# A change to a kernel

A Trainium2 kernel in raw Bass. Each change is traced through the code before it is run; then its result is given, and at the end why.

## The inputs

The reference program's inputs, by name, type and shape:

~~~text
x: float32 [2, 1024, 256]
ctx_1024: float32 [2, 64, 256]
mask_BxS2_bf1: bool [2, 64]
mask_SxS2_bk1: bool [1024, 64]
mask_BxSxS2_ik1: int32 [2, 1024, 64]
g_xattn: float32 [4]
g_ffn: float32 [4]
L0_xattn_Wq: float32 [256, 256]
L0_xattn_bq: float32 [256]
L0_xattn_Wk: float32 [256, 256]
L0_xattn_bk: float32 [256]
L0_xattn_Wv: float32 [256, 256]
L0_xattn_bv: float32 [256]
L0_xattn_Wo: float32 [256, 256]
L0_xattn_bo: float32 [256]
L0_xattn_gamma: float32 [256]
L0_xattn_beta: float32 [256]
L0_ffn_Wr: float32 [256, 8]
L0_ffn_br: float32 [8]
L0_ffn_W1: float32 [8, 256, 1024]
L0_ffn_b1: float32 [8, 1024]
L0_ffn_W2: float32 [8, 1024, 256]
L0_ffn_b2: float32 [8, 256]
L1_xattn_Wq: float32 [256, 256]
L1_xattn_bq: float32 [256]
L1_xattn_Wk: float32 [256, 256]
L1_xattn_bk: float32 [256]
L1_xattn_Wv: float32 [256, 256]
L1_xattn_bv: float32 [256]
L1_xattn_Wo: float32 [256, 256]
L1_xattn_bo: float32 [256]
L1_ffn_Wg: float32 [8, 256, 1024]
L1_ffn_Wu: float32 [8, 256, 1024]
L1_ffn_Wd: float32 [8, 1024, 256]
L2_xattn_Wq: float32 [256, 256]
L2_xattn_Wk: float32 [256, 256]
L2_xattn_Wv: float32 [256, 256]
L2_xattn_wq_h: float32 [256, 16]
L2_xattn_bq_h: float32 [16]
L2_xattn_wk_h: float32 [256, 16]
L2_xattn_bk_h: float32 [16]
L2_xattn_wv_h: float32 [256, 16]
L2_xattn_bv_h: float32 [16]
L2_xattn_Wo: float32 [256, 256]
L2_ffn_router_w: float32 [8, 256]
L2_ffn_w1: float32 [8, 256, 1024]
L2_ffn_b1: float32 [8, 1024]
L2_ffn_w2: float32 [8, 1024, 256]
L2_ffn_b2: float32 [8, 256]
L3_xattn_wq_kernel: float32 [256, 256]
L3_xattn_wq_bias: float32 [256]
L3_xattn_wk_kernel: float32 [256, 256]
L3_xattn_wk_bias: float32 [256]
L3_xattn_wv_kernel: float32 [256, 256]
L3_xattn_wv_bias: float32 [256]
L3_xattn_wo_kernel: float32 [256, 256]
L3_xattn_wo_bias: float32 [256]
L3_ffn_gate_w: float32 [256, 8]
L3_ffn_gate_b: float32 [8]
L3_ffn_w1: float32 [8, 256, 1024]
L3_ffn_b1: float32 [8, 1024]
L3_ffn_w2: float32 [8, 1024, 256]
L3_ffn_b2: float32 [8, 256]
~~~

## The kernel

This version passes the check below. Parts that the changes do not touch are left out, as marked.

~~~python
from contextlib import ExitStack
import numpy as np
import concourse.bass as bass
from concourse import mybir
ALU = mybir.AluOpType
ACT = mybir.ActivationFunctionType
AX = mybir.AxisListType
F32 = mybir.dt.float32
F32R = mybir.dt.float32r
BF16 = mybir.dt.bfloat16
U8 = mybir.dt.uint8
I32 = mybir.dt.int32
U32 = mybir.dt.uint32
P = 128
B, SEQ, D = 2, 1024, 256
S2 = 64
T = B * SEQ
NT = T // P
TB = NT // B
KD = D // P
GROUP = 4
GT = GROUP * P
NG = NT // GROUP
H, HD = 16, 16
HC = P // HD
# ... lines 26 to 31 stand in the diff
FC = F // P
LN_EPS = 1e-5
BIG = 3.0e38
MASKED = {1: -10000.0, 2: -1.0e9, 3: -1.0e9}
FH = 4
QUARTER = F // 4
UNITS = 4 * E
PAIRED = 2 * GT
# ... lines 40 to 48 left out
CAP = {0: 256, 2: 384, 3: 320}
ITEMS = {0: T // 256 + E - 1, 2: E, 3: E}
IR = {0: 256, 2: 384, 3: 384}
TOPK = {0: 1, 2: 1, 3: 2}
LOW_ON_VECTOR = {0: True, 2: True, 3: True}
# ... lines 54 to 58 left out
def build(nc, a, out, subs):
    with ExitStack() as ctx:
        def sb(name, shape, dt=F32, stack=ctx):
            return stack.enter_context(nc.sbuf_tensor(name, shape, dt))
        def sem(name):
            return ctx.enter_context(nc.semaphore(name))
        xs = sb("xs", [P, NT, D])
        lnx = sb("lnx", [P, NT, D])
        xT = sb("xT", [P, KD, T])
        ident = sb("ident", [P, P])
# ... lines 69 to 83 left out
        mask8 = sb("mask8", [P, TB, S2], U8)
        wat = sb("wat", [P, 4, KD, D])
        wraw = sb("wraw", [P, 4, PIECE])
        wsplit = sb("wsplit", [P, 16 * PIECE], F32R)
# ... lines 88 to 94 stand in the diff
        tri = sb("tri", [P, P], BF16)
        ones_b = sb("ones_b", [P, P], BF16)
        mask_b = sb("mask_b", [P, NT, E], BF16)
        desc = sb("desc", [P, E])
        first_row = sb("first_row", [P, E])
        r_p, r_e, r_key, r_oh1, r_oh2, r_keep, r_pos = (
            sb(n, [P, NT, E]) for n in ("r_p", "r_e", "r_key", "r_oh1", "r_oh2", "r_keep", "r_pos"))
        r_grid = sb("r_grid", [P, NT, E])
        r_count, r_items, r_upto = (sb(n, [P, E]) for n in ("r_count", "r_items", "r_upto"))
        steps = sb("steps", [P, E])
# ... lines 105 to 118 left out
        xflat = xT[:, :, :].rearrange("p k t -> p (k t)")
# ... lines 120 to 155 left out
        with ExitStack() as a0_mem:
# ... lines 157 to 166 left out
            q_pos = asb("q_pos", [P, 2, KD, GT])
            q_neg = asb("q_neg", [P, 2, KD, GT])
            q_den = asb("q_den", [P, 2, KD, GT])
            q_inv = asb("q_inv", [P, 2, KD, GT])
            q_o = asb("q_o", [P, KD, GT])
# ... lines 172 to 178 stand in the diff
        pair_up = [[pair_w[:, z, h, 0:UP_COLS].rearrange("p (o m w) -> p o m w", o=7, m=2) for h in range(2)] for z in range(2)]
        pair_down = [[pair_w[:, z, h, UP_COLS:W_COLS].rearrange("p (i d) -> p i d", i=2) for h in range(2)] for z in range(2)]
        pair_x_rest = wsplit[:, 4 * W_COLS:4 * W_COLS + 6 * PAIRED].rearrange("p (h o t) -> p h o t", h=2, o=3)
# ... lines 182 to 190 left out
        in_ctx, in_gate = sem("in_ctx"), sem("in_gate")
        in_x = [sem(f"in_x{g}") for g in range(NG)]
        in_wat, in_bias, in_mask = sem("in_wat"), sem("in_bias"), sem("in_mask")
        const_done, gates_done = sem("const_done"), sem("gates_done")
        ctx_tr, ctxT_done = sem("ctx_tr"), sem("ctxT_done")
        bn_done, var_done, std_done, ln_done = sem("bn_done"), sem("var_done"), sem("std_done"), sem("ln_done")
        tr_done, xt_done, xl_done = sem("tr_done"), sem("xt_done"), sem("xl_done")
        x_done, link_s, out_done = sem("x_done"), sem("link_s"), sem("out_done")
        a0_kv, a0_kmin, a0_kexp, a0_k, a0_kvcopy = (
            sem(f"a0_{n}") for n in ("kv", "kmin", "kexp", "k", "kvcopy"))
        a0_q, a0_r, a0_add, a0_den, a0_t, a0_num, a0_o, a0_proj, a0_res, a0_beta, a0_xb, a0_gam, std_ln = (
            sem(f"a0_{n}") for n in
            ("q", "r", "add", "den", "t", "num", "o", "proj", "res", "beta", "xb", "gam", "ln"))
        w_in = [sem(f"w_in{q}") for q in range(4)]
        w_hi, w_lo = sem("w_hi"), sem("w_lo")
        f_up, f_hi, f_lo, f_used, f_back = (sem(f"f_{n}") for n in ("up", "hi", "lo", "used", "back"))
        p_raw = [sem("p_raw0"), sem("p_raw1")]
        p_wsum, p_whi, p_wup, p_wdown = (sem(f"p_{n}") for n in ("wsum", "whi", "wup", "wdown"))
        p_xsum, p_xhi, p_xlo = (sem(f"p_{n}") for n in ("xsum", "xhi", "xlo"))
        p_early, p_up, p_copy, p_sum, p_act, p_h, p_hi, p_lo, p_down, p_y = (
            sem(f"p_{n}") for n in ("early", "up", "copy", "sum", "act", "h", "hi", "lo", "down", "y"))
        m_kv, m_kt, m_kblk, m_q, m_qt, m_s, m_min, m_max, m_sub, m_exp = (
            sem(f"m_{n}") for n in ("kv", "kt", "kblk", "q", "qt", "s", "min", "max", "sub", "exp"))
        m_ptr, m_pta, m_ptd, m_av, m_rs, m_oh, m_otr, m_ot, m_proj, m_bo = (
            sem(f"m_{n}") for n in ("ptr", "pta", "ptd", "av", "rs", "oh", "otr", "ot", "proj", "bo"))
# ... lines 216 to 221 stand in the diff
        m_act, y_half = sem("m_act"), sem("y_half")
        x_in = [sem("x_in0"), sem("x_in1")]
        y_st = [sem("y_st0"), sem("y_st1")]
        fetched = [sem(f"fetched{g}") for g in range(NG)]
        a2_w, a2_wc, a2_kv, a2_kvb, a2_mask, a2_pool, in_a2 = (sem(f"a2_{n}") for n in ("w", "wc", "kv", "kvb", "mask", "pool", "in"))
        a2_q, a2_qc, a2_s, a2_min, a2_max, a2_sub, a2_exp, a2_ptr, a2_pt, a2_av, a2_rs, a2_oh, a2_tr, a2_ot, a2_proj = (
            sem(f"a2_{n}") for n in ("q", "qc", "s", "min", "max", "sub", "exp", "ptr", "pt", "av", "rs", "oh", "tr", "ot", "proj"))
# ... lines 229 to 232 left out
        def x_block(kj, tp):
            k, j = int(kj[0]) - 1, int(kj[1]) - 1
            return xT[:, k, (2 * tp + j) * GT:(2 * tp + j + 1) * GT]
        def x_operand(half, op, tp):
            o, cols = X_OPS[op], slice(tp * GT, (tp + 1) * GT)
            if o < 4:
                return (xTh, xTl)[half][:, o // 2, o % 2 * PAIRED + tp * GT:o % 2 * PAIRED + (tp + 1) * GT]
# ... lines 240 to 247 left out
        LOGIT_BANK = {1: 2, 5: 4, 7: 4}
# ... lines 249 to 265 left out
        MOE = [l for l in (0, 2, 3) if f"ffn{l}" in subs]
        FETCHED, MC, ROW_MOVES, HOT = {}, {}, {}, {}
        for l in MOE:
            before = [b for b in MOE if b < l]
# ... lines 270 to 278 left out
        def _(sp):
            def load_x(g):
                sp.dma_start(xs[:, g * GROUP:(g + 1) * GROUP, :], x_dram[:, g * GROUP:(g + 1) * GROUP, :]).then_inc(in_x[g], 16)
            load_x(0)
            sp.dma_start(ctx_sb[:, :], a["ctx_1024"].rearrange("b s d -> (b s) d")).then_inc(in_ctx, 16)
            sp.dma_start(gates_raw[:, 0:4], row(a["g_xattn"], 4)).then_inc(in_gate, 16)
# ... lines 285 to 292 stand in the diff
                sp.dma_start(rb[:, 3, :], row(a["L3_ffn_gate_b"], E)).then_inc(in_moe, 16)
            def zero_outputs():
                sp.wait_ge(zeroed, 1)
                for l in (2, 3):
# ... lines 297 to 299 left out
            def expert_weights(layer, e, u, pieces=range(4)):
                w1, w2 = a[f"L{layer}_w1"], a[f"L{layer}_w2"]
                for q in pieces:
# ... lines 303 to 313 left out
            def moe(layer):
                items, tiles = ITEMS[layer], IR[layer] // P
                def expert_of(e):
                    return sp.value_load(item_expert[0:1, bass.ds(e, 1)], min_val=0, max_val=E - 1) if layer == 0 else e
# ... lines 318 to 353 left out
            def stream_ffn1():
# ... lines 355 to 366 left out
                with sp.Fori(1, E) as e:
# ... lines 368 to 411 left out
        def _(pool):
            pool.memset(ident[:, :], 0.0).then_inc(const_done, 1)
# ... lines 414 to 419 left out
            pool.affine_select(out=ident[:, :], in_=ident[:, :], compare_op=ALU.not_equal, fill=1.0,
                               base=0, pattern=[[-1, P]], channel_multiplier=1).then_inc(const_done, 1)
            pool.affine_select(out=hmask[:, :], in_=hmask[:, :], compare_op=ALU.is_ge, fill=0.0,
                               base=0, pattern=[[-HD, HC]], channel_multiplier=1).then_inc(const_done, 1)
# ... lines 424 to 429 stand in the diff
            pool.iota(first_row[:, :], pattern=[[SLOTS, E]], base=-1, channel_multiplier=0, allow_small_or_imprecise_dtypes=True).then_inc(const_done, 1)
            pool.iota(steps[:, :], pattern=[[IR[0], E]], base=0, channel_multiplier=0, allow_small_or_imprecise_dtypes=True).then_inc(const_done, 1)
            pool.iota(item_no[:, :], pattern=[[1, NT]], base=0, channel_multiplier=0, allow_small_or_imprecise_dtypes=True).then_inc(const_done, 1)
# ... lines 433 to 438 left out
            pool.affine_select(out=tri[:, :], in_=tri[:, :], compare_op=ALU.is_ge, fill=0.0,
# ... lines 440 to 525 left out
            def moe(layer):
                name = f"ffn{layer}"
                nth, items, tiles, on_pool = MOE.index(layer), ITEMS[layer], IR[layer] // P, not LOW_ON_VECTOR[layer]
# ... lines 529 to 550 left out
                pool.wait_ge(ln_kept, 16 * NG * (nth + 1))
                pool.wait_ge(r_idx, nth + 1)
# ... lines 553 to 588 left out
        def _(pe):
            def mm(out_, lhsT, rhs, start, stop):
                return pe.matmul(out_, lhsT, rhs, start=start, stop=stop)
            filler = ident[:, :].bitcast(BF16)
            def fill(bank, count):
                for _ in range(count):
                    pe.matmul(ps[:, bank, 0:2 * P], filler[:, 0:P], filler, start=True, stop=True)
            def turn_norm(n, wide=False, after=None):
                for g in range(NG):
                    pe.wait_ge(ln_done, NT * n + GROUP * (g + 1))
                    if g >= 2 and not wide:
                        pe.wait_ge(xt_done, NG * n + g - 1)
                    for t in range(GROUP):
                        for k in range(KD):
                            last = pe.transpose(ps[:, (g if wide else g % 2) * 2 + k, t * P:(t + 1) * P],
                                                lnx[:, g * GROUP + t, k * P:(k + 1) * P], ident[:, :])
                    last.then_inc(tr_done, 1)
                    if after and g >= 1:
                        after(g - 1)
                if after:
                    after(NG - 1)
            def turn_group(n, g):
                bank = TURN_BANK[n][g]
                pe.wait_ge(ln_done, NT * n + GROUP * (g + 1))
                if g >= 2:
                    pe.wait_ge(xt_done, NG * n + g - 1)
                for t in range(GROUP):
                    for k in range(KD):
                        last = pe.transpose(ps[:, bank + k, t * P:(t + 1) * P],
                                            lnx[:, g * GROUP + t, k * P:(k + 1) * P], ident[:, :])
                last.then_inc(tr_done, 1)
            def logits_group(layer, n, g):
# ... lines 621 to 633 stand in the diff
                last = pe.transpose(ps[:, 7, k * P:(k + 1) * P], ctx_sb[:, k * P:(k + 1) * P], ident[:, :])
            last.then_inc(ctx_tr, 1)
            fill(6, 28)
            def attn0():
                def turn(g):
                    pe.wait_ge(ln_done, GROUP * (g + 1))
                    if g >= 2:
                        pe.wait_ge(xt_done, g - 1)
                    for t in range(GROUP):
                        for k in range(KD):
                            last = pe.transpose(ps[:, 2 + g % 2 * 2 + k, t * P:(t + 1) * P],
                                                lnx[:, g * GROUP + t, k * P:(k + 1) * P], ident[:, :])
                    last.then_inc(tr_done, 1)
                def query(s):
                    pe.wait_ge(xt_done, s + 1)
                    if s > 0:
                        pe.wait_ge(a0_r, 5 * s - 1)
                    blk = slice(s * GT, (s + 1) * GT)
                    for c in range(KD):
                        for k in range(KD):
                            last = mm(ps[:, c, :], wat[:, 0, k, c * P:(c + 1) * P], xT[:, k, blk], k == 0, k == KD - 1)
                    last.then_inc(a0_q, 1)
                def numerator(s):
                    b = s * B // NG
                    pe.wait_ge(a0_add, s + 1)
                    for c in range(KD):
                        for k in range(KD):
                            last = mm(ps[:, 2 + c, :], kv0[:, 1 - b, k, c * P:(c + 1) * P], q_pos[:, s % 2, k, :], k == 0, k == KD - 1)
                    last.then_inc(a0_num, 1)
                def project(s):
                    pe.wait_ge(a0_o, s + 1)
                    if s > 0:
                        pe.wait_ge(a0_res, GROUP * s)
                    for t in range(GROUP):
                        o = ps[:, 4 + t // 2, (t % 2) * D:(t % 2 + 1) * D]
                        mm(o, ident[:, :], brow0[:, 2, :], True, False)
                        for c in range(KD):
                            last = mm(o, q_o[:, c, t * P:(t + 1) * P], wat[:, 3, c, :], False, c == KD - 1)
# ... lines 672 to 677 left out
                for i in (0, 1):
                    for k in range(KD):
                        last = mm(ps[:, 6, i * D:(i + 1) * D], ctxT[:, k, :], wat[:, 1 + i, k, :], k == 0, k == KD - 1)
# ... lines 681 to 683 left out
                fill(7, 16)
                pe.wait_ge(a0_k, 2)
                for b in range(B):
                    r = slice(b * S2, (b + 1) * S2)
                    for k in range(KD):
                        mm(ps[:, 7 - b, k * D:(k + 1) * D], k0[r, k * P:(k + 1) * P], v0[r, :], True, True)
                pe.wait_ge(xt_done, NG)
                for b in range(B):
                    r = slice(b * S2, (b + 1) * S2)
                    for k in range(KD):
                        last = mm(ps[:, 4 + b, k:k + 1], k0[r, k * P:(k + 1) * P], ones[r, :], True, True)
# ... lines 695 to 698 left out
                for s in range(NG):
# ... lines 700 to 702 left out
                    fill(7, 22)
                    project(s)
                for g in range(NG):
                    if g >= 2:
# ... lines 707 to 714 stand in the diff
                pe.wait_ge(in_wat, 64 * WAT[layer])
                pe.wait_ge(m_tab, 5 * (m + 1))
                for c in range(KD):
                    for k in range(KD):
                        mm(ps[:, 4, c * P:(c + 1) * P], wat[:, 1, k, c * P:(c + 1) * P], ctxT[:, k, :], k == 0, k == KD - 1)
                for b in range(B):
                    for k in range(KD):
                        last = mm(ps[:, 5, b * D:(b + 1) * D], ctxD[:, k, b, :, :], wat[:, 2, k, :], k == 0, k == KD - 1)
                last.then_inc(m_kv, 1)
                pe.wait_ge(x_done, NT * n - 4)
                fill(0, 30)
# ... lines 726 to 731 left out
                def query(i):
                    for c in range(KD):
                        for k in range(KD):
                            last = mm(ps[:, 0, c * P:(c + 1) * P], wat[:, 0, k, c * P:(c + 1) * P], xT[:, k, bass.ts(i, P)], k == 0, k == KD - 1)
                    last.then_inc(m_q, 1)
                def scores(i, first=False):
# ... lines 738 to 740 left out
                    for c in range(KD):
                        for r in range(STRIPS):
                            d = slice(r * SP_ROWS, (r + 1) * SP_ROWS)
                            last = mm(ps[:, 1 + r, c * D:(c + 1) * D], qt[d, 0, c, :],
# ... lines 745 to 747 left out
                def turn_probs(i, j):
                    pe.wait_ge(m_exp, base + i + 1)
                    for q in range(PAIRS):
                        last = pe.transpose(ps[:, 3 + q // 4, (q % 4) * P:(q % 4 + 1) * P], sc[:, j, 2 * q:2 * q + 2, :], ident[:, :])
                    last.then_inc(m_ptr, 1)
                def values(i):
                    pe.wait_ge(m_pta, base + i + 1)
                    pe.wait_ge(m_ptd, base + i + 1)
                    for q in range(PAIRS):
                        r, c = q // (KD * SP_PAIRS), q // SP_PAIRS % KD
                        v = c * (PAIRS // KD) + r * SP_PAIRS + q % SP_PAIRS
                        last = mm(ps[:, 5, v * VC:(v + 1) * VC], pt[:, q, :], vblk[:, i // TB, v, :], True, True)
                    last.then_inc(m_av, 1)
                def turn_heads(i):
                    pe.wait_ge(m_oh, base + i + 1)
                    for c in range(KD):
                        last = pe.transpose(ps[:, 6, c * P:(c + 1) * P], oh[:, c * P:(c + 1) * P], ident[:, :])
                    last.then_inc(m_otr, 1)
                def output(i):
# ... lines 767 to 769 left out
                    for c in range(KD):
                        last = mm(ps[:, 7, 0:D], ot[:, c, :], wat[:, 3, c, :], c == 0, c == KD - 1)
                    last.then_inc(m_proj, 1)
                def step(i, j, first=False, ahead=True):
                    if ahead:
                        query(i + 2)
                    else:
                        fill(0, 6)
                    turn_probs(i, j)
                    if not ahead:
                        fill(0, 6)
# ... lines 781 to 787 left out
                pe.wait_ge(xt_done, NG * n + 1)
# ... lines 789 to 794 left out
                pe.wait_ge(xt_done, NG * (n + 1))
                fill(7, 32)
# ... lines 797 to 801 left out
                fill(0, 6)
                turn_heads(NT - 1)
                output(NT - 1)
                fill(0, 26)
            def ffn1(n):
                turn_norm(n, wide=True)
# ... lines 808 to 817 left out
                def down(z, j, i):
                    for d in range(KD):
                        o, w = ps[:, 6 + d, :], slice(d * P, (d + 1) * P)
                        mm(o, pair_down[z][0][:, i, w], h_hi[:, 2 * i + j, :], i == 0, False)
                        mm(o, pair_down[z][0][:, i, w], h_lo[:, 2 * i + j, :], False, False)
                        last = mm(o, pair_down[z][1][:, i, w], h_hi[:, 2 * i + j, :], False, i == 1)
# ... lines 824 to 829 left out
                def group(u, z, tp, first=False, fresh_x=False, fresh_next=False, end=False):
# ... lines 831 to 835 left out
                    if first:
                        pe.wait_ge(xt_done, NG * n + 3)
# ... lines 838 to 840 left out
                    if first:
                        fill(UC, 24)
# ... lines 843 to 858 left out
                    if not first:
                        pe.wait_ge(p_wdown, u + tp)
                        if fresh_x:
                            pe.wait_ge(xt_done, NG * (n + 1))
# ... lines 863 to 867 left out
                    if first:
                        pe.wait_ge(xt_done, NG * (n + 1))
                        fill(7, 40)
# ... lines 871 to 907 left out
                def back(i, bank, at):
                    for d in range(KD):
                        last = pe.transpose(ps[:, bank, at * D + d * P:at * D + (d + 1) * P], xT[:, d, i * P:(i + 1) * P], ident[:, :])
# ... lines 911 to 929 left out
                for i in range(3 * GROUP, NT):
                    back(i, BACK[i // 2], i % 2)
            def moe(layer, n):
# ... lines 933 to 939 stand in the diff
                    for i in range(NT):
                        pe.matmul(ps[:, 6, 0:E], ones_b[:, :], mask_b[:, i, :], start=(i == 0), stop=(i == NT - 1))
                rank = ps[:, 5, 0:NT * E].rearrange("p (t e) -> p t e", t=NT)
                pe.matmul(rank, tri[:, :], mask_b[:, :, :], start=True, stop=False, skip_group_check=True)
                for i in range(NT - 1):
                    last = pe.matmul(rank[:, i + 1:NT, :], ones_b[:, :], mask_b[:, i:i + 1, :].to_broadcast([P, NT - 1 - i, E]),
                                     start=False, stop=(i == NT - 2), skip_group_check=True)
                last.then_inc(r_rank, 1)
                fill(7, {0: 44, 2: 28, 3: 42}[layer])
                used = IR[layer] // P * items
                pe.wait_ge(r_code, 2 * (nth + 1))
# ... lines 951 to 957 left out
                fill(4, 44)
                def turn_rows(e, s):
                    pe.wait_ge(x_in[s], 16 * (ROW_MOVES[layer][s] + tiles) + 8 * tiles * (e - s))
                    for k in range(KD):
                        for j in range(tiles):
                            last = pe.transpose(ps[:, 6 + k, j * P:(j + 1) * P], x_row[:, s, j, k * P:(k + 1) * P], ident[:, :])
                    last.then_inc(x_tr, 1)
                def up(e, s, f, start=False):
# ... lines 966 to 972 left out
                    tok = slice(s * GT * 2, s * GT * 2 + cap)
                    o = ps[:, f % 2, 0:cap]
                    for k in range(KD):
                        mm(o, whi[:, s, k, w], xTh[:, k, tok], k == 0, False)
                        mm(o, whi[:, s, k, w], xTl[:, k, tok], False, False)
                        last = mm(o, wlo[:, s, k, w], xTh[:, k, tok], False, k == KD - 1)
                    last.then_inc(f_up, 1)
                def down(e, s, f):
# ... lines 981 to 986 left out
                    for d in range(KD):
# ... lines 988 to 990 left out
                        mm(o, whi[:, s, q, w], h_hi[:, f % 4, 0:cap], f == 0, False)
                        mm(o, whi[:, s, q, w], h_lo[:, f % 4, 0:cap], False, False)
                        last = mm(o, wlo[:, s, q, w], h_hi[:, f % 4, 0:cap], False, f == FC - 1)
                    last.then_inc(f_used, 1)
                def turn_back(e, s):
                    pe.wait_ge(y_out, PRIMED + EXPERTS[name] + e + 1)
                    for j in range(tiles):
                        for k in range(KD):
                            o = ps[:, 6 + j // 2, (j % 2) * D + k * P:(j % 2) * D + (k + 1) * P]
                            last = pe.transpose(o, y_t[:, k, j * P:(j + 1) * P], ident[:, :])
# ... lines 1001 to 1015 left out
                fill(4, 10)
# ... lines 1017 to 1033 left out
            def attn2(n):
                pe.wait_ge(in_wat, 64 * WAT[2])
                pe.wait_ge(in_a2, 48)
                for i in range(3):
                    for c in range(KD):
                        for k in range(KD):
                            last = mm(ps[:, 6, (i * KD + c) * HD:(i * KD + c + 1) * HD], wat[:, i, k, c * P:(c + 1) * P],
# ... lines 1041 to 1044 left out
                for k in range(KD):
                    mm(ps[0:HD, 7, 0:P], wqkv[:, 1, k, :], ctxT[:, k, :], k == 0, k == KD - 1)
                for b in range(B):
                    for k in range(KD):
                        last = mm(ps[:, 6, b * HD:(b + 1) * HD], ctxD[:, k, b, :, :], wqkv[:, 2, k, :], k == 0, k == KD - 1)
                last.then_inc(a2_kv, 1)
                pe.wait_ge(x_done, NT * n - 2)
                fill(0, 24)
                def turn(g):
                    pe.wait_ge(ln_done, NT * n + GROUP * (g + 1))
                    if g >= 2:
                        pe.wait_ge(xt_done, NG * n + g - 1)
                    for t in range(GROUP):
                        for k in range(KD):
                            last = pe.transpose(ps[:, g % 2 * 2 + k, t * P:(t + 1) * P],
                                                lnx[:, g * GROUP + t, k * P:(k + 1) * P], ident[:, :])
                    last.then_inc(tr_done, 1)
                def query(g):
                    pe.wait_ge(xt_done, NG * n + g + 1)
                    if g >= 2:
                        pe.wait_ge(a2_qc, g - 1)
                    for k in range(KD):
                        last = mm(ps[0:HD, A2_Q[g], :], wqkv[:, 0, k, :], xT[:, k, g * GT:(g + 1) * GT], k == 0, k == KD - 1)
                    last.then_inc(a2_q, 1)
                def scores(h):
                    pe.wait_ge(a2_qc, 2 * (h + 1))
                    pe.wait_ge(a2_kvb, 3)
                    for t in range(TB):
                        i = h * TB + t
                        last = mm(ps[:, A2_S[h], t * S2:(t + 1) * S2], qhT[:, i * P:(i + 1) * P], khT[:, h, :], True, True)
                    last.then_inc(a2_s, 1)
                def turn_probs(h):
                    pe.wait_ge(a2_exp, h + 1)
                    for q in range(PAIRS // 2):
                        i = h * TB + 2 * q
                        last = pe.transpose(ps[:, A2_PTR[h], q * P:(q + 1) * P], sc[:, 0, i:i + 2, :], ident[:, :])
                    last.then_inc(a2_ptr, 1)
                def values(h):
                    pe.wait_ge(a2_pt, h + 1)
                    for q in range(PAIRS // 2):
                        for r in range(2):
                            half = slice(r * S2, (r + 1) * S2)
                            last = mm(ps[:, A2_AV[h] + r, q * (HD + 1):(q + 1) * (HD + 1)], pt[half, h * PAIRS // 2 + q, :], vh[half, h, :], True, True)
# ... lines 1088 to 1097 left out
                fill(3, 6)
# ... lines 1099 to 1101 left out
                fill(0, 6)
                for i in range(NT + 1):
# ... lines 1104 to 1107 left out
                    if i < NT:
# ... lines 1109 to 1111 left out
                        pe.transpose(ps[:, A2_TR[i % 2], 0:P], oh8[:, i, :, :], ident[:, :]).then_inc(a2_tr, 1)
                    if i > 0:
# ... lines 1114 to 1118 left out
                        mm(ps[:, A2_PROJ[(i - 1) % 2], 0:D], ot8[:, (i - 1) % 2, :], wo8[:, :], True, True).then_inc(a2_proj, 1)
                fill(7, 40)
# ... lines 1121 to 1129 left out
        def _(act):
# ... lines 1131 to 1133 left out
            act.activation(ctxT[:, :, :], ps[:, 7, 0:D].rearrange("p (k s) -> p k s", k=KD), ACT.Copy).then_inc(ctxT_done, 1)
            def copy_turned(n, dst, wide=False):
                for g in range(NG):
                    act.wait_ge(tr_done, NG * n + g + 1)
                    act.activation(dst[:, :, g * GT:(g + 1) * GT], ps[:, (g if wide else g % 2) * 2:(g if wide else g % 2) * 2 + 2, :],
                                   ACT.Copy).then_inc(xt_done, 1)
            act.wait_ge(const_done, 9)
            def copy_group(n, g):
                act.wait_ge(tr_done, NG * n + g + 1)
                act.activation(xT[:, :, g * GT:(g + 1) * GT], ps[:, TURN_BANK[n][g]:TURN_BANK[n][g] + 2, :], ACT.Copy).then_inc(xt_done, 1)
            def group_rstd(j, g):
                four = slice(g * GROUP, (g + 1) * GROUP)
                act.wait_ge(var_done, GROUP * (j + 1))
                act.activation(st_std[:, four], mv[:, four, 1], ACT.Ln, bias=eps[:, :]).then_inc(std_ln, 1)
                act.wait_ge(std_ln, j + 1)
# ... lines 1149 to 1154 stand in the diff
                    act.activation(xT[:, :, g * GT:(g + 1) * GT], ps[:, 2 + g % 2 * 2:4 + g % 2 * 2, :], ACT.Copy).then_inc(xt_done, 1)
                def features(s):
                    act.wait_ge(a0_q, s + 1)
# ... lines 1158 to 1189 left out
                for s in range(NG):
                    if s + 2 < NG:
                        features(s + 2)
                    if s + 1 < NG:
                        denominator(s + 1)
# ... lines 1195 to 1201 stand in the diff
                act.wait_ge(in_bias, bias_at[layer])
                for c in range(KD):
                    act.activation(kt[:, c, :], ps[:, 4, c * P:(c + 1) * P], ACT.Identity, bias=bcol[:, KD + c:KD + c + 1]).then_inc(m_kt, 1)
                for g in range(NG):
                    norm_rstd(n, g)
# ... lines 1207 to 1214 left out
                def probs(i):
                    act.wait_ge(m_ptr, base + i + 1)
                    act.activation(pt[:, 0:4, :], ps[:, 3, :].rearrange("p (q t) -> p q t", q=4), ACT.Copy).then_inc(m_pta, 1)
                def heads(i):
                    act.wait_ge(m_otr, base + i + 1)
                    act.activation(ot[:, :, :], ps[:, 6, 0:D].rearrange("p (c t) -> p c t", c=KD), ACT.Copy).then_inc(m_ot, 1)
# ... lines 1221 to 1228 left out
                copy_group(n, 0)
                query(0)
                copy_group(n, 1)
                copy_group(n, 2)
                query(1)
                copy_group(n, 3)
# ... lines 1235 to 1243 left out
                if layer == 1:
                    for g in range(NG):
                        norm_rstd(n + 1, g)
            def ffn1(n):
                act.preload_act_table(ACT.Silu)
                def copy(g):
                    act.wait_ge(tr_done, NG * n + g + 1)
                    act.activation(xT[:, :, g * GT:(g + 1) * GT], ps[:, 2 * g:2 * g + 2, :], ACT.Copy).then_inc(xt_done, 1)
                def x_high(op, tp):
# ... lines 1253 to 1255 left out
                    else:
                        act.wait_ge(xt_done, NG * n + 2 * tp + int(op[1]))
                        src = x_block(op, tp)
                    act.activation(x_operand(0, op, tp), src, ACT.Copy).then_inc(p_xhi, 1)
                def keep(G, m, i):
# ... lines 1261 to 1268 left out
                    act.activation(dst, ps[:, 3 * m + (1 if i == 2 else 2), :], ACT.Copy).then_inc(p_copy, 1)
# ... lines 1270 to 1277 left out
                def high(G, c):
                    act.wait_ge(p_h, 4 * G + CHUNK[c])
                    act.activation(h_hi[:, SLOT[c], :], ps[:, H_BANK[c], :], ACT.Copy).then_inc(p_hi, 1)
# ... lines 1281 to 1332 left out
                act.activation(wqkv[:, :, :, :], ps[:, 6, 0:3 * KD * HD].rearrange("p (i k j) -> p i k j", i=3, k=KD), ACT.Copy).then_inc(a2_wc, 1)
                for g in range(NG):
                    norm_rstd(n + 1, g)
            def moe(layer, n):
                name = f"ffn{layer}"
                nth, cap, items, tiles = MOE.index(layer), CAP[layer], ITEMS[layer], IR[layer] // P
                func = {0: ACT.Relu, 2: ACT.Gelu, 3: ACT.Relu}[layer]
                def weights_upper(u, s, q):
# ... lines 1341 to 1349 stand in the diff
                            norm_rstd(n, g)
                    weights_upper(0, 0, 0)
# ... lines 1352 to 1358 stand in the diff
                    act.preload_act_table(ACT.Gelu)
                def rows_upper(e, s):
                    act.wait_ge(x_tr, EXPERTS[name] + e + 1)
                    act.activation(xTh[:, :, s * GT * 2:s * GT * 2 + cap], ps[:, 6:8, 0:cap], ACT.Copy).then_inc(x_hi, 1)
                def hidden(e, f, ex, start=False):
# ... lines 1364 to 1369 left out
                    act.activation(h_hi[:, f % 4, 0:cap], ps[:, f % 2, 0:cap], ACT.Copy).then_inc(f_hi, 1)
                def expert(e, s, start=False, end=False):
                    ex = act.value_load(item_expert[0:1, bass.ds(e, 1)], min_val=0, max_val=E - 1) if layer == 0 else e
                    for f in range(FC):
                        hidden(e, f, ex, start)
                        if f % 2 == 0 and not end:
                            if f == 4 and not start:
                                act.wait_ge(f_used, CHUNKS[name] + e * FC + 1)
                            weights_upper(e + 1, 1 - s, f // 2)
# ... lines 1379 to 1398 left out
            def attn2(n):
                def query(g):
                    act.wait_ge(a2_q, g + 1)
                    act.activation(qhT[:, g * GT:(g + 1) * GT], ps[0:HD, A2_Q[g], :], ACT.Identity, bias=bh[:, 0:1]).then_inc(a2_qc, 1)
                def copy(g):
                    act.wait_ge(tr_done, NG * n + g + 1)
                    act.activation(xT[:, :, g * GT:(g + 1) * GT], ps[:, g % 2 * 2:g % 2 * 2 + 2, :], ACT.Copy).then_inc(xt_done, 1)
# ... lines 1406 to 1409 left out
                def probs(h):
                    act.wait_ge(a2_ptr, h + 1)
                    act.activation(pt[:, h * PAIRS // 2:(h + 1) * PAIRS // 2, :], ps[:, A2_PTR[h], :].rearrange("p (q t) -> p q t", q=PAIRS // 2),
                                   ACT.Copy).then_inc(a2_pt, 1)
# ... lines 1414 to 1423 left out
                for i in range(NT):
# ... lines 1425 to 1431 left out
                    act.activation(ot8[:, i % 2, :], ps[:, A2_TR[i % 2], 0:P], ACT.Copy).then_inc(a2_ot, 1)
                    if i in (7, 11, 15):
                        norm_rstd(n + 1, (i - 7) // 4)
# ... lines 1435 to 1443 left out
        def _(dve):
# ... lines 1445 to 1455 left out
            def norm_group(n, g):
                dve.wait_ge(std_done, norm_no(n, g) + 1)
                for i in range(g * GROUP, (g + 1) * GROUP):
                    dve.tensor_scalar(lnx[:, i, :], xs[:, i, :], mv[:, i, 0:1], st_rstd[:, i:i + 1],
                                      ALU.subtract, ALU.mult).then_inc(ln_done, 1)
            def norm(n):
                for g in range(NG):
                    norm_group(n, g)
# ... lines 1464 to 1467 left out
            def attn0():
# ... lines 1469 to 1486 left out
                def residual(s):
                    dve.wait_ge(a0_proj, s + 1)
                    for t in range(GROUP):
                        i = s * GROUP + t
                        dve.tensor_tensor(lnx[:, i, :], lnx[:, i, :], ps[:, 4 + t // 2, (t % 2) * D:(t % 2 + 1) * D], ALU.add).then_inc(a0_res, 1)
                    for i in range(s * GROUP, (s + 1) * GROUP):
                        dve.wait_ge(a0_res, i + 1)
# ... lines 1494 to 1527 left out
                for s in range(NG):
# ... lines 1529 to 1531 left out
                    if s > 0:
                        second_norm(s - 1)
                        norm_moments(1, s - 1)
# ... lines 1535 to 1543 stand in the diff
                dve.wait_ge(fetched[g], 16 * FETCHED[layer])
                for i in range(g * GROUP, (g + 1) * GROUP):
                    ins = dve.scalar_tensor_tensor(out=xs[:, i, :], in0=lnx[:, i, :], scalar=r_w[:, 0, i:i + 1], in1=xs[:, i, :],
                                                   op0=ALU.mult, op1=ALU.add)
# ... lines 1548 to 1637 left out
            def ffn1(n):
# ... lines 1639 to 1668 left out
                def add_up(G, tp, j, fresh=False):
                    dve.wait_ge(p_down, 2 * G + j + 1)
                    blk = slice((2 * tp + j) * GT, (2 * tp + j + 1) * GT)
                    if fresh:
                        dve.tensor_copy(xT[:, :, blk], ps[:, 6:8, :]).then_inc(p_y, 1)
                    else:
                        dve.tensor_tensor(xT[:, :, blk], xT[:, :, blk], ps[:, 6:8, :], ALU.add).then_inc(p_y, 1)
                def group(G, tp, first=False, fresh=False, x_next=False, x_now=False):
# ... lines 1677 to 1690 left out
                    if x_next:
                        dve.wait_ge(xt_done, NG * (n + 1))
# ... lines 1693 to 1712 left out
                dve.wait_ge(xt_done, NG * n + 2)
# ... lines 1714 to 1718 left out
                dve.wait_ge(xt_done, NG * n + 3)
# ... lines 1720 to 1747 left out
            def per_token(v, k=E):
                return v.unsqueeze(2).to_broadcast([P, NT, k])
            def per_expert(v):
                return v.unsqueeze(1).to_broadcast([P, NT, E])
# ... lines 1752 to 1755 left out
            def first_rows_of_items():
                def pair(u, v, op):
                    return dve.tensor_tensor(r_grid[:, :, :], u.unsqueeze(2).to_broadcast([P, NT, E]), v.unsqueeze(1).to_broadcast([P, NT, E]), op)
                def square(u, v, op):
                    return dve.tensor_tensor(r_grid[:, 0:E, :], u.unsqueeze(2).to_broadcast([P, E, E]), v.unsqueeze(1).to_broadcast([P, E, E]), op)
                link(dve.tensor_copy(r_count[:, :], ps[:, 6, 0:E]))
                link(square(r_count[:, :], steps[:, :], ALU.is_gt))
                link(dve.tensor_reduce(r_items[:, :], r_grid[:, 0:E, :], AX.X, ALU.add))
                link(square(desc[:, :], desc[:, :], ALU.is_le))
                link(dve.tensor_tensor(r_grid[:, 0:E, :], r_grid[:, 0:E, :], r_items[:, :].unsqueeze(1).to_broadcast([P, E, E]), ALU.mult))
                link(dve.tensor_reduce(r_upto[:, :], r_grid[:, 0:E, :], AX.X, ALU.add))
                link(pair(item_no[:, :], r_upto[:, :], ALU.is_ge))
                link(dve.tensor_reduce(r_m[:, :], r_grid[:, :, :], AX.X, ALU.add))
                dve.tensor_scalar(item_expert[:, :], r_m[:, :], float(E - 1), None, ALU.min).then_inc(r_item, 1)
# ... lines 1770 to 1777 stand in the diff
                    link(dve.tensor_tensor(r_p[:, :, :], logits, per_expert(rb[:, layer, :]), ALU.add))
                    logits = r_p[:, :, :]
                link(dve.tensor_reduce(r_m[:, :], logits, AX.X, ALU.max))
                ins = dve.tensor_tensor(r_p[:, :, :], logits, per_token(r_m[:, :]), ALU.subtract)
# ... lines 1782 to 1785 left out
                dve.wait_ge(r_sub, nth + 1)
# ... lines 1787 to 1790 left out
                    link(dve.tensor_tensor(r_pos[:, :, :], r_pos[:, :, :], per_token(r_s[:, :]), ALU.subtract))
                    link(choose(r_oh2[:, :, :], r_pos[:, :, :], 0.0))
                    dve.tensor_tensor(mask_b[:, :, :], r_oh1[:, :, :], r_oh2[:, :, :], ALU.add).then_inc(r_mask, 1)
                    chosen = (r_oh1[:, :, :], r_oh2[:, :, :])
# ... lines 1795 to 1800 stand in the diff
                if layer == 0:
                    first = first_rows_of_items()
                if layer:
                    dve.tensor_scalar(r_keep[:, :, :], rank, float(CAP[layer]), FAR, ALU.is_gt, ALU.mult).then_inc(link_s, 1)
# ... lines 1805 to 1823 left out
                dve.wait_ge(r_code, 2 * nth + 1)
# ... lines 1825 to 1830 left out
                dve.wait_ge(r_tok, nth + 1)
# ... lines 1832 to 1834 left out
            def weigh(layer, nth):
                k, two = slice(0, TOPK[layer]), TOPK[layer] == 2
                dve.wait_ge(r_exp, nth + 1)
# ... lines 1838 to 1847 left out
                link(dve.scalar_tensor_tensor(out=r_w[:, k, :], in0=r_top[:, k, :], scalar=gates[:, 4 + layer:5 + layer],
                                              in1=r_kept[:, k, :], op0=ALU.mult, op1=ALU.mult))
            def moe(layer, n):
                name = f"ffn{layer}"
# ... lines 1852 to 1862 stand in the diff
                def rows_lower(e, s):
                    dve.wait_ge(x_hi, EXPERTS[name] + e + 1)
                    tok = slice(s * GT * 2, s * GT * 2 + cap)
                    dve.tensor_tensor(xTl[:, :, tok], ps[:, 6:8, 0:cap], xTh[:, :, tok].bitcast(F32), ALU.subtract).then_inc(x_lo, 1)
# ... lines 1867 to 1869 left out
                def output(e, s):
                    ex = dve.value_load(item_expert[0:1, bass.ds(e, 1)], min_val=0, max_val=E - 1) if layer == 0 else e
# ... lines 1872 to 1881 left out
                def weights_lower(u, s, q):
                    dve.wait_ge(w_hi, PIECES[name] + 4 * u + q + 1)
                    dve.tensor_tensor(wlo[:, s, q, :], wraw[:, q, :], whi[:, s, q, :].bitcast(F32), ALU.subtract).then_inc(w_lo, 1)
                def expert(e, s, start=False, end=False):
                    for f in range(FC):
                        lower(e, f)
                        if LOW_ON_VECTOR[layer] and f % 2 == 1 and not end:
                            weights_lower(e + 1, 1 - s, f // 2)
# ... lines 1890 to 1917 left out
            def attn2(n):
# ... lines 1919 to 1939 left out
                norm_group(n, 0)
                norm_group(n, 1)
# ... lines 1942 to 1947 left out
                norm_group(n, 2)
                norm_group(n, 3)
# ... lines 1950 to 1982 left out
def kernel(**inputs):
# ... lines 1984 to 1991 left out
    for layer, names in ((1, "L1_xattn_b{}"), (3, "L3_xattn_w{}_bias")):
# ... lines 1993 to 1996 left out
    for layer in (0, 1):
# ... lines 1998 to 2001 left out
    for layer, (router, w, b) in {0: ("L0_ffn_Wr", "W", "b"), 2: ("L2_ffn_router_w", "w", "b"), 3: ("L3_ffn_gate_w", "w", "b")}.items():
        arrays[f"router{layer}"] = arr(router).T if layer == 2 else arr(router)
        arrays[f"router{layer}"] = np.ascontiguousarray(arrays[f"router{layer}"])
# ... lines 2005 to 2015 left out
~~~

## The check

Each version is built for the chip and then run in the instruction-level simulator with its race detector on. The run must end, and the outputs must be finite and agree with the reference within bounds. A version can fail by a data race, a semaphore race, a deadlock, NaN or inf, wrong values, a read of memory that it has not written, or a refusal by the build. The simulator fills memory that was never written with NaN and refuses most reads of bytes that still belong to an earlier tile. The race detector takes semaphore waits and drains, with what follows from them, as order. Queue order serves between TensorE's matmuls and transposes, except in the row-tile case below; on another engine it does not order a compute instruction's write after an earlier compute instruction's read, whatever the distance. It also counts as data races, when nothing orders them, two engines on one PSUM bank and 32-partition quadrant, reads included; two matmuls from different row tiles of one tiling mode into one bank and quadrant; and two Pool instructions in which different Q7 cores both read or both write the same 16 partitions, the cores being counted from each operand's start partition. A wait on an engine's compute instruction covers its earlier compute instructions. Most reads of SBUF or PSUM bytes last written under another tensor's name are refused, padding included.

## Change 1, to the kernel above

~~~diff
--- before.py
+++ after.py
@@ -26,6 +26,7 @@
 PAIRS = H // 2
 STRIPS = 2
 SP_ROWS, SP_HEADS, SP_PAIRS = P // STRIPS, HC // STRIPS, HC // STRIPS // 2
+ER = 32
 VC = 2 * HD + 2
 E = 8
 F = 1024
@@ -88,7 +89,7 @@
         whi = wsplit[:, 0:8 * PIECE].rearrange("p (s q w) -> p s q w", s=2, q=4)
         wlo = wsplit[:, 8 * PIECE:16 * PIECE].rearrange("p (s q w) -> p s q w", s=2, q=4)
         ps = ctx.enter_context(nc.psum_tensor("ps", [P, 8, 512], F32))
-        wr = sb("wr", [P, 4, KD, E])
+        wr = sb("wr", [P, 4, KD, ER])
         rb = sb("rb", [P, 4, E])
         b1c = sb("b1c", [P, 4, E * FC])
         b2c = sb("b2c", [P, 4, E * KD])
@@ -172,7 +173,7 @@
         xTh = sb("xTh", [P, KD, T], F32R)
         xTl = sb("xTl", [P, KD, T], F32R)
         h_act = sb("h_act", [P, 2, GT])
-        h_32 = sb("h_32", [P, 2, GT])
+        logit_rows = sb("logit_rows", [P, NG, P])
         h_hi = sb("h_hi", [P, FH, GT], F32R)
         h_lo = sb("h_lo", [P, FH, GT], F32R)
         pair_w = wsplit[:, 0:4 * W_COLS].rearrange("p (s h w) -> p s h w", s=2, h=2)
@@ -216,6 +217,7 @@
         m_tab = sem("m_tab")
         in_moe, zeroed = sem("in_moe"), sem("zeroed")
         r_logits, r_sub, r_exp, r_mask, r_rank, r_idx = (sem(f"r_{n}") for n in ("logits", "sub", "exp", "mask", "rank", "idx"))
+        r_lt, r_lc, wr_zero = (sem(f"r_{n}") for n in ("lt", "lc", "wr"))
         r_item, r_code, r_hot, r_tok, ln_kept = sem("r_item"), sem("r_code"), sem("r_hot"), sem("r_tok"), sem("ln_kept")
         x_tr, x_hi, x_lo, y_out, y_tr, y_copied = (
             sem(n) for n in ("x_tr", "x_hi", "x_lo", "y_out", "y_tr", "y_copied"))
@@ -285,8 +287,9 @@
             sp.dma_start(gates_raw[:, 4:8], row(a["g_ffn"], 4)).then_inc(in_gate, 16)
             load_x(1)
             def load_moe():
+                sp.wait_ge(wr_zero, 1)
                 for l in (0, 2, 3):
-                    sp.dma_start(wr[:, l, :, :], a[f"router{l}"].rearrange("(k p) e -> p k e", p=P)).then_inc(in_moe, 16)
+                    sp.dma_start(wr[:, l, :, 0:E], a[f"router{l}"].rearrange("(k p) e -> p k e", p=P)).then_inc(in_moe, 16)
                     sp.dma_start(b1c[:, l, :], a[f"b1_{l}"]).then_inc(in_moe, 16)
                     sp.dma_start(b2c[:, l, :], a[f"b2_{l}"]).then_inc(in_moe, 16)
                 sp.dma_start(rb[:, 0, :], row(a["L0_ffn_br"], E)).then_inc(in_moe, 16)
@@ -424,6 +427,7 @@
             pool.wait_ge(const_done, 8)
             pool.affine_select(out=hmask[:, :], in_=hmask[:, :], compare_op=ALU.is_ge, fill=0.0,
                                base=HD - 1, pattern=[[HD, HC]], channel_multiplier=-1).then_inc(const_done, 1)
+            pool.memset(wr[:, :, :, :], 0.0).then_inc(wr_zero, 1)
             pool.memset(ones_b[:, :], 1.0).then_inc(const_done, 1)
             pool.memset(tri[:, :], 1.0).then_inc(const_done, 1)
             pool.iota(desc[:, :], pattern=[[-1, E]], base=E, channel_multiplier=0, allow_small_or_imprecise_dtypes=True).then_inc(const_done, 1)
@@ -621,13 +625,25 @@
                 if g == 0:
                     pe.wait_ge(in_moe, 16 * 11)
                 pe.wait_ge(xt_done, NG * n + g + 1)
-                for i in range(g * GROUP, (g + 1) * GROUP):
-                    for k in range(KD):
-                        last = mm(ps[:, LOGIT_BANK[n], i * E:(i + 1) * E], xT[:, k, i * P:(i + 1) * P], wr[:, layer, k, :], k == 0, k == KD - 1)
-                    if i < NT - 1:
-                        fill(3 if n == 1 else 7, 1)
+                if g == 0 and n == 1:
+                    pe.wait_ge(a0_res, NT)
+                for k in range(KD):
+                    for t in range(GROUP):
+                        i = g * GROUP + t
+                        last = mm(ps[t * ER:(t + 1) * ER, 5, g * P:(g + 1) * P], wr[:, layer, k, :], xT[:, k, i * P:(i + 1) * P], k == 0, k == KD - 1)
+                last.then_inc(r_lt, 1)
+            def logits_back(layer, n, g):
+                pe.wait_ge(r_lc, NG * MOE.index(layer) + g + 1)
+                last = pe.transpose(ps[:, LOGIT_BANK[n], g * P:(g + 1) * P], logit_rows[:, g, :], ident[:, :])
                 if g == NG - 1:
                     last.then_inc(r_logits, 1)
+            def logits_step(layer, n, g):
+                logits_group(layer, n, g)
+                if g > 0:
+                    logits_back(layer, n, g - 1)
+                if g == NG - 1:
+                    fill(3 if n == 1 else 7, 6)
+                    logits_back(layer, n, g)
             pe.wait_ge(const_done, 9)
             pe.wait_ge(in_ctx, 16)
             for k in range(KD):
@@ -707,8 +723,8 @@
                         fill(3, 20)
                     turn_group(1, g)
                     if g > 0:
-                        logits_group(0, 1, g - 1)
-                logits_group(0, 1, NG - 1)
+                        logits_step(0, 1, g - 1)
+                logits_step(0, 1, NG - 1)
             attn0()
             def mha(layer, m, n):
                 name = f"ffn{layer - 1}"
@@ -933,7 +949,7 @@
                 name = f"ffn{layer}"
                 nth, cap, items, tiles = MOE.index(layer), CAP[layer], ITEMS[layer], IR[layer] // P
                 if layer:
-                    turn_norm(n, after=lambda g: logits_group(layer, n, g))
+                    turn_norm(n, after=lambda g: logits_step(layer, n, g))
                 fill(7, 24 if TOPK[layer] == 1 else 42)
                 pe.wait_ge(r_mask, nth + 1)
                 if layer == 0:
@@ -1149,6 +1165,9 @@
                 act.activation(st_rstd[:, four], st_std[:, four], ACT.Exp, scale=-0.5).then_inc(std_done, 1)
             def norm_rstd(n, g):
                 group_rstd(norm_no(n, g), g)
+            def copy_logits(layer, g):
+                act.wait_ge(r_lt, NG * MOE.index(layer) + g + 1)
+                act.activation(logit_rows[:, g, :], ps[:, 5, g * P:(g + 1) * P], ACT.Copy).then_inc(r_lc, 1)
             def attn0():
                 def copy(g):
                     act.wait_ge(tr_done, g + 1)
@@ -1195,7 +1214,8 @@
                     if s > 0:
                         norm_rstd(1, s - 1)
                     group_rstd(NG + 2 * s, s)
-                norm_rstd(1, NG - 1)
+                copy_group(1, 0)
+                copy_group(1, 1)
             attn0()
             def mha(layer, m, n):
                 act.wait_ge(m_kv, m + 1)
@@ -1341,9 +1361,17 @@
                     act.wait_ge(w_in[q], 16 * (LOADS[name][q] + u + 1))
                     act.activation(whi[:, s, q, :], wraw[:, q, :], ACT.Copy).then_inc(w_hi, 1)
                 if layer == 0:
-                    for g in range(NG):
-                        copy_group(n, g)
-                        weights_upper(0, 0, g)
+                    weights_upper(0, 0, 0)
+                    weights_upper(0, 0, 1)
+                    norm_rstd(n, NG - 1)
+                    copy_logits(layer, 0)
+                    weights_upper(0, 0, 2)
+                    copy_group(n, 2)
+                    copy_logits(layer, 1)
+                    copy_group(n, 3)
+                    copy_logits(layer, 2)
+                    copy_logits(layer, 3)
+                    weights_upper(0, 0, 3)
                 else:
                     if layer == 3:
                         for g in range(NG - 1):
@@ -1352,7 +1380,12 @@
                     norm_rstd(n, NG - 1)
                     for q in range(1, 4):
                         weights_upper(0, 0, q)
-                    copy_turned(n, xT)
+                    for g in range(NG):
+                        act.wait_ge(tr_done, NG * n + g + 1)
+                        act.activation(xT[:, :, g * GT:(g + 1) * GT], ps[:, g % 2 * 2:g % 2 * 2 + 2, :], ACT.Copy).then_inc(xt_done, 1)
+                        if g > 0:
+                            copy_logits(layer, g - 1)
+                    copy_logits(layer, NG - 1)
                 act.wait_ge(r_sub, nth + 1)
                 act.activation(r_e[:, :, :], r_p[:, :, :], ACT.Exp).then_inc(r_exp, 1)
                 if layer == 2:
@@ -1535,9 +1568,9 @@
                     if s > 1:
                         norm_group(1, s - 2)
                     residual(s)
+                norm_group(1, NG - 2)
                 second_norm(NG - 1)
                 norm_moments(1, NG - 1)
-                norm_group(1, NG - 2)
                 norm_group(1, NG - 1)
             attn0()
             def add_rows(layer, n, g):
@@ -1770,8 +1803,8 @@
                 link(dve.tensor_tensor(r_count[:, :], r_upto[:, :], r_items[:, :], ALU.subtract))
                 link(dve.tensor_scalar(r_count[:, :], r_count[:, :], float(IR[0]), -1.0, ALU.mult, ALU.add))
                 return r_count[:, :]
-            def route(layer, nth, n):
-                logits = ps[:, LOGIT_BANK[n], 0:NT * E].rearrange("p (t e) -> p t e", t=NT)
+            def route(layer, nth, n, meanwhile):
+                logits = ps[:, LOGIT_BANK[n], :].rearrange("p (t e) -> p t e", t=NT)[:, :, 0:E]
                 two = TOPK[layer] == 2
                 dve.wait_ge(r_logits, nth + 1)
                 if layer != 2:
@@ -1795,6 +1828,7 @@
                 else:
                     choose(mask_b[:, :, :], r_p[:, :, :], 0.0).then_inc(r_mask, 1)
                     chosen = (mask_b[:, :, :],)
+                meanwhile()
                 rank = ps[:, 5, 0:NT * E].rearrange("p (t e) -> p t e", t=NT)
                 dve.wait_ge(r_rank, nth + 1)
                 first = first_row[:, 0:E]
@@ -1852,11 +1886,12 @@
                 nth, cap, items, tiles = MOE.index(layer), CAP[layer], ITEMS[layer], IR[layer] // P
                 if layer:
                     norm(n)
-                if LOW_ON_VECTOR[layer]:
-                    for q in range(4):
+                def weights_lower(*pieces):
+                    for q in pieces:
                         dve.wait_ge(w_hi, PIECES[name] + q + 1)
                         dve.tensor_tensor(wlo[:, 0, q, :], wraw[:, q, :], whi[:, 0, q, :].bitcast(F32), ALU.subtract).then_inc(w_lo, 1)
-                route(layer, nth, n)
+                weights_lower(0, 1)
+                route(layer, nth, n, lambda: weights_lower(2, 3))
                 weigh(layer, nth)
                 if cap < IR[layer]:
                     link(dve.memset(y_t[:, :, cap:SLOTS], 0.0))
~~~

### Trace

1. The diff, hunk by hunk.
- `ER = 32`; `wr` grows from [P, 4, KD, 8] to [P, 4, KD, 32].
- `h_32` [P, 2, GT] is replaced by `logit_rows` [P, 4, 128].
- New semaphores `r_lt`, `r_lc`, `wr_zero`.
- SP: `load_moe` waits `wr_zero >= 1`, loads `wr[:, l, :, 0:E]`.
- Pool: memset of all of `wr`, increments `wr_zero`.
- PE: `logits_group` writes bank 5, partitions `t*32:(t+1)*32`, columns `g*128:(g+1)*128`; `logits_back` transposes `logit_rows[:, g, :]` into `LOGIT_BANK[n]`; `logits_step` joins them, in attn0 and `moe`.
- ACT: `copy_logits` reads bank 5, writes `logit_rows`; `copy_group(1, 0)`, `copy_group(1, 1)` move into attn0; `norm_rstd(n, 3)` moves into `moe(0)`; layers 2, 3 interleave `copy_logits` with the xT copies.
- DVE: `norm_group(1, 2)` moves earlier; `route` reads a strided view of the logit bank; `weights_lower(2, 3)` moves inside `route`.

2. `wr`. The memset increments `wr_zero`, SP waits for 1 before the router DMAs, and PE waits `in_moe >= 176` (11 DMAs, count unchanged) at g = 0. Memset, DMA, matmul are chained; columns 8:32 are zeros written under the name `wr`. The printed Pool lines before the memset wait only on `const_done`, Pool's own count. The memset does not touch `const_done`, so the waits for 9 keep their meaning.

3. Space and names. `wr` grows by 4·2·24·4 = 768 bytes; `h_32` (4096) against `logit_rows` (2048) gives back 2048. No printed line still names `h_32`.

4. Matmul legality. lhsT `wr[:, layer, k, :]` is K = 128, M = 32; rhs is 128 columns; output starts at partition 0, 32, 64, 96. The Trainium skill, "TensorE: Matmul & The Clock Gate", gives these four starts as the column tile positions. All four use the same row tile, so the row-tile rule is not met. Accumulation: k = 0 for t = 0..3 sets `start`, each clearing bits only in its own quadrant of bank 5; k = 1 then adds where k = 0 set the bits. Group g+1 clears the bits of group g's columns, whose sums are finished; the data stays.

5. Layout. Bank 5 at partition t·32+e, column g·128+p holds the logit of token p, tile 4g+t, expert e. The transpose puts it at partition p, column g·128+t·32+e = i·32+e. The view `(t e)` with t = 16 gives e = 32, and `[:, :, 0:E]` picks the eight experts. All 512 columns are written before `r_logits`, which the last transpose carries. Values agree.

6. New counts. `r_lt` and `r_lc` rise by 4 per MoE layer; waits are 4·nth+g+1: 1..4, 5..8, 9..12. One engine increments each, in order. No semaphore race.

7. Bank 5: PE writes of group g+1 against ACT's read of group g. `copy_logits(layer, g)` reads `ps[:, 5, g*P:(g+1)*P]` on all four quadrants and increments `r_lc`. `logits_step(g+1)` runs `logits_group(g+1)` first and only afterwards `logits_back(g)`, which holds the wait on `r_lc`. Question: does another wait put the read before those matmuls? The only wait in `logits_group` for g > 0 is `xt_done >= NG*n + g + 1`, an ACT count that covers ACT's earlier instructions.
Layer 0, n = 1. ACT order: `copy_group(1,0)` (xt_done 5), `copy_group(1,1)` (6), weights 0, 1, `norm_rstd(1,3)`, `copy_logits(0)`, weights 2, `copy_group(2)` (7), `copy_logits(1)`, `copy_group(3)` (8), `copy_logits(2)`, `copy_logits(3)`.
PE order: turn 0, turn 1, group 0, turn 2, group 1, back 0, turn 3, group 2, back 1, group 3, back 2, back 3.
- Group 1 waits `xt_done >= 6`. Copy 6 precedes `copy_logits(0)`. Turn 2 before it waits `ln_done >= 28` and `xt_done >= 5`. `ln_done` 28 comes from DVE `norm_group(1, 2)`, which needs `std_done` from `norm_rstd(1, 2)`, an ACT instruction inside attn0, also earlier. So nothing printed orders `copy_logits(0)` (columns 0:128) against group 1 (columns 128:256).
- Group 2 follows back 0 (`r_lc >= 1`) and waits `xt_done >= 7`; `copy_logits(1)` comes after copy 7. Unordered.
- Group 3 waits 8, which covers `copy_logits(1)`, not `copy_logits(2)`. Unordered.
Lines 699 to 706 hold only the loop head before `fill(3, 20)` and older code, which cannot wait on the new `r_lc`.

8. Do disjoint columns help? The Trainium skill, "PSUM — Partial Sum Buffer", states that two engines on one bank and quadrant collide even at different addresses, and the check counts it. The matmuls write each of the four quadrants of bank 5 and the ACT read spans all 128 partitions. Three unordered pairs stand in layer 0.

9. Layers 2, 3 (n = 5, 7). ACT: copy 0, copy 1, logits 0, copy 2, logits 1, copy 3, logits 2, logits 3. PE group 1 waits `xt_done >= 4n+2`, copy 1, issued just before `copy_logits(0)`; both sides are released by nearly the same event. The same conflict repeats for every g from 1 to 3.

10. Earlier users of bank 5 in layer 0. `residual` reads banks 4, 5; group 0 waits `a0_res >= 16`, closing it. `TURN_BANK` is left out, so a clash of turn banks with banks 5 or 2 cannot be tested. For layers 2, 3 `ln_done` covers earlier DVE reads.

11. Later users. `rank` writes bank 5 after `r_mask`, and after back 3 waited `r_lc >= 4nth+4`; closed. Transposes into the logit bank meet DVE only after `r_logits`. `logit_rows` is rewritten in the next layer after `r_lt`, which follows the previous transposes on PE.

12. Deadlock in layer 0. `copy_logits(0)` needs group 0: `xt_done` 5 and `a0_res` 16, both earlier. `copy_group(2)` needs turn 2, which needs `ln_done` 28, now earlier on DVE. Back 0 needs `copy_logits(0)`, issued before `copy_group(2)`. Turn 3 needs `ln_done` 32, from `norm_rstd(1,3)`, issued before any `copy_logits`. `weights_lower(2, 3)` needs `weights_upper(0,0,3)`, which follows `copy_logits(3)` and precedes ACT's wait on `r_sub`; `r_sub` is raised before `meanwhile()`. No cycle. The `std_done` order is unchanged: `norm_rstd(1,3)` still follows `group_rstd(10, 3)`.

13. Remaining moves. `copy_group(1,0)` overwrites xT columns 0:512 after `tr_done` 5, which follows the attn0 queries on PE. The inner `weights_lower` drops the `LOW_ON_VECTOR` test, true for all three layers; `w_lo` counts stay in order. The later redefinition of `weights_lower` comes after `route` has called the lambda.

14. Weighing. Build, layout, counts and liveness close on printed lines. The open fault is step 7: ACT's read of bank 5 and the next group's matmuls into the same bank and quadrants have no order on any schedule, first at group 1 of layer 0, again in layers 2 and 3. The run is expected to stop on a PSUM bank conflict.

Verdict before the run: it fails with a data race (chance of passing: 6 in 100).

### Result

The version failed with a data race.

~~~text
PsumBankConflict: PSUM bank conflict (core 0): Activation READ(ps) and the earlier PE WRITE(ps) both use PSUM bank 5, partitions 0-31, and nothing orders them: the earlier instruction is PE instruction #315 and engine Activation is only synchronized with PE instructions through #282.
Prior Instruction I-1665 :  PE Matmult out=[dt.float32@ps_set+2688:[[4096, 32], [1, 128]]] in=[dt.float32@xT_set+2560:[[4096, 128], [1, 128]], dt.float32@wr_set+32:[[256, 128], [1, 32]]] start_tensor_calc=False stop_tensor_calc=True tile_size=(128, 32) tile_position=(0, 0) 
Current Instruction I-7548 : ACT Activation wait:S[r_lt]>=1 out=[dt.float32@logit_rows_set:[[512, 128], [1, 128]]] in=[dt.float32@ps_set+2560:[[4096, 128], [1, 128]], 0, 1, 0] func=ActivationFunctionType.Copy  update:S[r_lc]++1
~~~

## Trying a fix

Steps 7 to 9 found it: the PE write at `ps_set+2688` is group 1's matmul, the Activation read at `ps_set+2560` is `copy_logits(0, 0)`. `logits_group` must wait for the preceding group's `r_lc`; placed there, one wait serves all three layers.

~~~diff
--- before.py
+++ after.py
@@ -626,4 +626,6 @@
                     pe.wait_ge(in_moe, 16 * 11)
                 pe.wait_ge(xt_done, NG * n + g + 1)
+                if g > 0:
+                    pe.wait_ge(r_lc, NG * MOE.index(layer) + g)
                 if g == 0 and n == 1:
                     pe.wait_ge(a0_res, NT)
~~~

Group g now starts only after ACT has read group g-1, and that read already waits for `r_lt` of its own group. The counts are 1..3, 5..7 and 9..11. No cycle appears: `copy_logits(g-1)` needs at most the xT copy of group g, whose turn PE issues before `logits_group` of g. The left-out `TURN_BANK` could still hide a second conflict on bank 5 or 2, which is the main remaining risk. Chance of passing: 86 in 100.

The patched version passed the check.

The run confirms the cure, in the simulator only; the patched version was not run on a chip. The wait gives up the overlap of one group's logit matmuls with the previous group's copy. Calling `logits_back` before `logits_group` in `logits_step` would also order them. The forecast's "needs at most the xT copy of group g" is false in layer 0: `copy_logits(layer, 0)` also follows two `weights_upper` calls and `norm_rstd(n, NG - 1)`.

## Why change 1 failed

The Trainium skill, "PSUM — Partial Sum Buffer", supplies the deciding rule: two engines may not use one bank and quadrant at once, even at disjoint columns. That page reports an error status and wrong read data, so on a chip the run could return wrong logits where the two overlap in time (not run). Before the change no ScalarE copy read the logits; VectorE read them in `LOGIT_BANK[n]` after `r_logits`, behind all groups.

The trace in hindsight. Steps 7 and 8 decided the case: step 7 set the two accesses side by side and step 8 supplied the bank and quadrant rule. Their conclusions hold.

Lines 699 to 706, named in step 7, hold the loop head and older code. Lines 699 to 704 are the loop over `s`, with lines 700 to 702 left out. That loop ends before the first logit matmul, and the loop over `g` that issues the groups is printed, so the conclusion does not rest on the left-out lines. The message confirms that nothing orders the first pair. The later pairs of steps 7 and 9 are the same fault; the failing run stopped before them, and the added wait covers them too. Step 10's doubt about the left-out `TURN_BANK` and step 12's deadlock check are settled for the patched version, in the simulator only.

To carry over. When TensorE fills successive column ranges of one PSUM bank while ScalarE or VectorE copies out an earlier range, check that waits order the next matmuls and that copy, one way or the other, or that the two use different banks or different quadrants; disjoint columns in the same bank and quadrant do not separate them.
